# Window attention, causal attention, feed-forward and expert mixture over image tokens

A Trainium2 kernel in raw Bass, and a series of changes to it. Each change is traced through the code, then its result is given.

The kernel runs five stages over 4096 tokens, each in its own function with its own blocks, buffers and semaphores. window_attention loops twice over groups of four heads: the tensor engine projects eight chunks into PSUM, the scalar and vector engines evacuate them, gpsimd builds window sums, and 24 accumulators of kind A are finished by combine on the vector engine and sent to o_s by sync. Within that stage the semaphore o_ready starts at 1 through a small memset and rises by one per combine, and readers and writers of the shared buffers wait on its running count. The chunked stages after it go through over_chunks, which gives each of the eight chunks a slot e that alternates between 0 and 1. Causal attention, feed-forward and a two-expert mixture then work on tokens kept in SBUF, and the last stage writes out_tokens.

## The inputs

The reference program's inputs, by name, type and shape:

~~~text
x: float32 [1, 256, 64, 64]
L0_conv_Wq: float32 [256, 256]
L0_conv_Wk: float32 [256, 256]
L0_conv_Wv: float32 [256, 256]
L0_conv_Wout: float32 [256, 768]
L0_conv_bout: float32 [256]
L1_attn_Wq: float32 [256, 256]
L1_attn_bq: float32 [256]
L1_attn_Wk: float32 [256, 256]
L1_attn_bk: float32 [256]
L1_attn_Wv: float32 [256, 256]
L1_attn_bv: float32 [256]
L1_attn_W1: float32 [256, 256]
L1_attn_b1: float32 [256]
L1_attn_W2: float32 [256, 256]
L1_attn_b2: float32 [256]
L1_attn_g_ln: float32 [256]
L1_attn_beta_ln: float32 [256]
L1_attn_g_lnff: float32 [256]
L1_attn_beta_lnff: float32 [256]
L1_ffn_Wr: float32 [256, 8]
L1_ffn_br: float32 [8]
L1_ffn_W1: float32 [8, 256, 512]
L1_ffn_b1: float32 [8, 512]
L1_ffn_W2: float32 [8, 512, 256]
L1_ffn_b2: float32 [8, 256]
L1_ffn_gamma: float32 [256]
L1_ffn_beta: float32 [256]
~~~

## The kernel

This version passes the check below. Parts that the changes do not touch are left out, as marked.

~~~python
from contextlib import ExitStack
import numpy as np
import concourse.bass as bass
from concourse import mybir
P = 128
ALU = mybir.AluOpType
ACT = mybir.ActivationFunctionType
F32 = mybir.dt.float32
BF16 = mybir.dt.bfloat16
U32 = mybir.dt.uint32
AX_X = mybir.AxisListType.X
SIDE = 64
NTOK = SIDE * SIDE
DIM = 256
KC = DIM // P
HEADS = 8
HD = DIM // HEADS
GH = P // HD
NG = HEADS // GH
BLK = 8
NB = SIDE // BLK
REACH = (4, 2, 1)
NW = len(REACH)
CHUNK = BLK * SIDE
NCH = NTOK // CHUNK
TPC = CHUNK // P
# ... lines 27 to 37 left out
def window_masks():
    place, total = mask_columns()
    m = np.zeros((P, total), np.float32)
    b, r, c = (v.reshape(P, 1) for v in np.unravel_index(np.arange(P), (2, BLK, BLK)))
    for (kind, n, side), (at, width) in place.items():
        if kind == "A":
            qb, qr, qc = (v.reshape(1, -1) for v in np.unravel_index(np.arange(width), (2 * n + 2, BLK, BLK)))
            qx = (qb - n) * BLK + qc
            kx = b * BLK + c
            rows = r >= qr if side == 0 else r < qr
            ok = rows & (kx >= qx - n * BLK) & (kx < qx + n * BLK)
        else:
            qy, qc = (v.reshape(1, -1) for v in np.unravel_index(np.arange(width), (2 * n * BLK, BLK)))
            qb = qy // BLK - (n - 1)
            cols = c >= qc if side == 0 else c < qc
            ok = cols & (np.abs(qb - b) < n)
        m[:, at:at + width] = ok
    return m
def block_average():
# ... lines 57 to 59 left out
    return np.concatenate([avg, ones], 1).astype(np.float32)
def waits_apart(engine):
    engine.nop(nofuse=True)
def frame_plan():
# ... lines 64 to 80 left out
def window_attention(nc, x, wqkv, cmat, masks, o_s):
# ... lines 82 to 90 left out
    NU = len(units)
# ... lines 92 to 94 left out
    NT, NA = tiles_before[-1] // 2, len(plan)
    acc_tiles = [tiles_before[u + 1] // 2 for u in last_unit]
    NACC = NA // 2
    SLOTS, SB, LAG, BEHIND = 3, 4, 2, 4
    place, mcols = mask_columns()
    norm_units = [u for u, (a, t, h) in enumerate(units) if t is None]
    with ExitStack() as ctx:
        def sb(name, shape, dt=F32):
            return ctx.enter_context(nc.sbuf_tensor(name, shape, dt))
        def sem(name):
            return ctx.enter_context(nc.semaphore(name))
# ... lines 106 to 126 left out
        bank = ctx.enter_context(nc.psum_tensor("bank", [P, 8, 512], F32))
# ... lines 128 to 153 left out
        WIN_STEPS = [4, 6, 6]
        BOX_STEPS = 2 * (1 + 6) + 2 * (1 + 2)
# ... lines 156 to 161 left out
        def sigmoids(act, g, c):
            b = 4 * (c % 2)
            cols = slice(c * CHUNK, (c + 1) * CHUNK)
            act.wait_ge(proj_done, g * (6 * NCH) + 6 * c + 1)
            nc.scalar.activation(q[:, cols], bank[:, b, :], ACT.Sigmoid).then_inc(qk_made, 1)
            act.wait_ge(proj_done, g * (6 * NCH) + 6 * c + 2)
            nc.scalar.activation(k[:, cols], bank[:, b + 1, :], ACT.Sigmoid).then_inc(qk_made, 1)
            act.wait_ge(proj_done, g * (6 * NCH) + 6 * c + 6)
            nc.scalar.activation(side_sum[:, cols], bank[:, b + 2, :], ACT.Sigmoid).then_inc(ktok_made, 1)
        block = ctx.enter_context(nc.Block())
        @block.sync
        def _(sp):
            sp.dma_start(cm[:], cmat).then_inc(consts_in, 16)
            sp.dma_start(mask[:], masks).then_inc(consts_in, 16)
            for kc in range(KC):
                sp.dma_start(xg[:, kc, :], x[kc]).then_inc(x_first, 16)
            with sp.Fori(0, NG) as g:
                sp.wait_ge(o_ready, g * NACC + 1)
                sp.dma_start(wg[:], wqkv[bass.ds(g, 1)].rearrange("a p k n -> p (a k) n")).then_inc(w_in, 16)
                sp.wait_ge(gn_coef, 1)
                for kc in range(KC):
                    sp.dma_start(xg[:, kc, :], x[kc]).then_inc(x_in, 16)
                sp.wait_ge(v_ready, g + 1)
                for b in range(2):
                    for px in range(2):
                        vb_half = vb[64 * b:64 * b + 64].rearrange("p (Y X e) c -> p Y X e c", Y=NB // 2, e=2)
                        va_half = va[64 * px:64 * px + 64].rearrange("p (Y e X) c -> p Y e X c", e=2, X=NB // 2)
                        for yp in range(NB // 2):
                            sp.dma_start(vb_half[:, yp, :, px, :], va_half[:, yp, b, :, :]).then_inc(vb_in, 16)
                done = 0
                for a, (kind, w, i, tiles) in enumerate(plan):
                    if kind == "A":
                        done += 1
                        sp.wait_ge(o_ready, g * NACC + done + 1)
                        sp.dma_start(o_s[i, :, bass.ds(g * NW + w, 1), :], o_sb[:, (done - 1) % 2:(done - 1) % 2 + 1, :]
                                     ).then_inc(o_out[(done - 1) % 2], 16)
            for e in range(2):
                sp.wait_ge(o_out[e], 16 * NG * NACC // 2)
        @block.gpsimd
        def _(pool):
            with pool.Fori(0, NG) as g:
                pool.wait_ge(o_ready, g * NACC + 1)
                waits_apart(pool)
                nc.gpsimd.memset(scan_keep, 1.0).then_inc(keep_step, 1)
                pool.wait_ge(keep_step, 2 * g + 1)
                waits_apart(pool)
                nc.gpsimd.memset(scan_keep.rearrange("p (y x) -> p y x", x=SIDE)[:, :, 0:1], 0.0).then_inc(keep_step, 1)
                pool.wait_ge(qk_made, g * 2 * NCH + 2 * NCH)
                waits_apart(pool)
                for y in range(NB):
                    nc.gpsimd.tensor_copy(
# ... lines 213 to 221 left out
                def widen(out, src, along_y, reach):
                    nonlocal step
                    def part(v, lo, hi):
                        return v[:, lo:hi] if along_y else v[:, :, lo:hi]
                    waits_apart(pool)
                    nc.gpsimd.tensor_copy(out, src).then_inc(box_step, 1)
                    step += 1
# ... lines 229 to 241 left out
                for w, n in enumerate(REACH):
                    h = n * BLK
                    top = SIDE - 1
                    def difference(out, src, wait):
                        if wait is not None:
                            pool.wait_ge(win_step, wait)
                        waits_apart(pool)
                        nc.gpsimd.tensor_copy(out[:, 0:h + 1], src[:, h - 1:2 * h]).then_inc(win_step, 1)
                        if h < SIDE // 2:
# ... lines 251 to 261 left out
                    for y in range(NB):
                        nc.gpsimd.tensor_tensor(
                            qwk[:, y * CHUNK:(y + 1) * CHUNK].rearrange("p (X r c) -> p X r c", X=NB, c=BLK),
                            wk[:, :, BLK * y:BLK * y + BLK].rearrange("p (X c) r -> p X r c", c=BLK),
                            q[:, y * CHUNK:(y + 1) * CHUNK].rearrange("p (X r c) -> p X r c", X=NB, c=BLK),
                            ALU.mult).then_inc(qwk_ready, 1)
        @block.scalar
        def _(act):
            act.wait_ge(gn_step, 3)
            act.wait_ge(consts_set, 1)
            nc.scalar.activation(gn[:, 8:10], gn[:, 8:10], ACT.Sqrt, bias=eps_t[:, 0:1]).then_inc(gn_sqrt, 1)
            act.wait_ge(gn_coef, 1)
            with act.Fori(0, NG) as g:
# ... lines 275 to 283 left out
                sigmoids(act, g, NCH - 1)
                act.wait_ge(vn_step, g * 4 + 2)
                nc.scalar.activation(rv, rv, ACT.Sqrt).then_inc(v_sqrt, 1)
                act.wait_ge(scan_x, g + 1)
                nc.scalar.activation(dx, integral[:].rearrange("p (y x) -> p x y", x=SIDE), ACT.Copy
# ... lines 289 to 296 left out
                sides = 0
                for a, (kind, w, i, tiles) in enumerate(plan):
                    if kind != "B":
                        continue
                    act.wait_ge(weighed, g * NT + acc_tiles[a])
                    if i == 0 and w > 0:
                        act.wait_ge(o_ready, g * NACC + NB * w + 1)
                    sides += 1
                    nc.scalar.activation(
                        side_sum[:].rearrange("p (Y X n) -> p Y X n", Y=NB, X=NB)[:, :, i],
                        bank[:, acc_bank(a), :].rearrange("p (Y n) -> p Y n", Y=NB), ACT.Copy).then_inc(side_out, 1)
        @block.vector
        def _(dve):
            nc.vector.memset(eps_t[:, 0:1], 1e-5).then_inc(consts_set, 1)
            nc.vector.memset(eps_t[:, 1:2], 1e-5).then_inc(o_ready, 1)
            dve.wait_ge(x_first, 16 * KC)
            for kc in range(KC):
                for c in range(NCH):
                    last = nc.vector.bn_stats(stats[:, kc, c, :], xg[:, kc, c * CHUNK:(c + 1) * CHUNK])
            last.then_inc(gn_step, 1)
            dve.wait_ge(gn_step, 1)
# ... lines 318 to 322 left out
            var = gn[:, 0:4].rearrange("p (k s) -> p k s", s=2)[:, :, 1]
            nc.vector.tensor_tensor(gn[:, 4:6], mean, mean, ALU.mult).then_inc(gn_coef2, 1)
            dve.wait_ge(gn_coef2, 1)
            nc.vector.tensor_tensor(var, var, gn[:, 4:6], ALU.add).then_inc(gn_coef2, 1)
            dve.wait_ge(gn_psum, 1)
            nc.vector.tensor_copy(gn[:, 4:8], bank[:, 0, 0:4]).then_inc(gn_coef2, 1)
            dve.wait_ge(gn_coef2, 3)
            gm = gn[:, 4:8].rearrange("p (k s) -> p k s", s=2)
            nc.vector.tensor_tensor(gn[:, 10:12], gm[:, :, 0], gm[:, :, 0], ALU.mult).then_inc(gn_coef2, 1)
            dve.wait_ge(gn_coef2, 4)
            nc.vector.tensor_tensor(gn[:, 8:10], gm[:, :, 1], gn[:, 10:12], ALU.subtract).then_inc(gn_step, 1)
            dve.wait_ge(gn_sqrt, 1)
            nc.vector.reciprocal(gn[:, 8:10], gn[:, 8:10]).then_inc(gn_coef2, 1)
            dve.wait_ge(gn_coef2, 5)
            nc.vector.scalar_tensor_tensor(out=gn[:, 12:14], in0=gm[:, :, 0], scalar=-1.0, in1=gn[:, 8:10],
                                           op0=ALU.mult, op1=ALU.mult).then_inc(gn_coef, 1)
            with dve.Fori(0, NG) as g:
                for c in range(NCH):
                    b = 4 * (c % 2)
                    dve.wait_ge(proj_done, g * (6 * NCH) + 6 * c + 6)
                    nc.vector.tensor_copy(va[:, TPC * c:TPC * c + TPC, :].rearrange("p t c -> p (t c)"),
                                          bank[:, b + 3, :]).then_inc(v_copied, 1)
                dve.wait_ge(v_copied, NCH * (g + 1))
                vf = va[:].rearrange("p t c -> p (t c)")
                nc.vector.tensor_tensor(sq, vf, vf, ALU.mult).then_inc(vn_step, 1)
                dve.wait_ge(vn_step, g * 4 + 1)
                nc.vector.tensor_reduce(rv, sq.rearrange("p (n c) -> p n c", c=HD), AX_X, ALU.add
                                        ).then_inc(vn_step, 1)
                dve.wait_ge(k_raster, (g + 1) * NB)
                dve.wait_ge(keep_step, 2 * g + 2)
                nc.vector.tensor_tensor_scan(integral[:], scan_keep, integral[:], 0.0, ALU.mult, ALU.add
                                             ).then_inc(scan_x, 1)
                dve.wait_ge(v_sqrt, g + 1)
                nc.vector.tensor_scalar(rv, rv, 1e-12, None, ALU.max).then_inc(vn_step, 1)
                dve.wait_ge(vn_step, g * 4 + 3)
                nc.vector.reciprocal(rv, rv).then_inc(vn_step, 1)
                dve.wait_ge(vn_step, g * 4 + 4)
                vh = vf.rearrange("p (n c) -> p n c", c=HD)
                nc.vector.tensor_tensor(vh, vh, rv.unsqueeze(2).to_broadcast([P, 32 * GH, HD]), ALU.mult
                                        ).then_inc(v_ready, 1)
                dve.wait_ge(turned, g + 1)
                nc.vector.tensor_tensor_scan(integral[:], scan_keep, xg[:, 0, :], 0.0, ALU.mult, ALU.add
                                             ).then_inc(integral_made, 1)
                def combine(a, n_a):
                    kind, w, i, _ = plan[a]
                    cols = slice(i * CHUNK, (i + 1) * CHUNK)
                    dve.wait_ge(weighed, g * NT + acc_tiles[a])
                    dve.wait_ge(side_out, g * NACC + NB * (w + 1))
                    if n_a >= 2:
                        dve.wait_ge(o_out[n_a % 2], (g * (NACC // 2) + n_a // 2) * 16)
                    ob = both[:, :]
                    nc.vector.tensor_tensor(ob, bank[:, acc_bank(a), :], side_sum[:, cols], ALU.add
                                            ).then_inc(sum_step, 1)
                    dve.wait_ge(sum_step, g * NACC + n_a + 1)
                    dve.wait_ge(norm_step, g * NACC + n_a + 1)
                    nc.vector.tensor_tensor(
                        o_sb[:, n_a % 2, :].rearrange("p (r X c) -> p X r c", X=NB, c=BLK),
                        ob.rearrange("p (X r c) -> p X r c", X=NB, c=BLK),
                        rnorm[:, n_a % 2, :].rearrange("p (X r c) -> p X r c", X=NB, c=BLK), ALU.mult).then_inc(o_ready, 1)
                dve.wait_ge(integral_made, g + 1)
                combined = norms = 0
                a_accs = [a for a in range(NA) if plan[a][0] == "A"]
                for u, (a, t, hp) in enumerate(units):
                    kind, w, i, tiles = plan[a]
                    dve.wait_ge(scored, g * NU + u + 1)
                    if t is None:
                        if norms >= 2:
                            dve.wait_ge(o_ready, g * NACC + norms)
                        rn = rnorm[:, norms % 2, :]
                        norms += 1
                        nc.vector.tensor_scalar(rn, scores_at(u, 0, CHUNK), 1e-6, None, ALU.add
                                                ).then_inc(masked, 1)
                        dve.wait_ge(masked, g * NU + u + 1)
                        nc.vector.reciprocal(rn, rn).then_inc(norm_step, 1)
                    else:
                        side, key, pair, lo, hi = t
# ... lines 399 to 408 left out
                        m = m[:, off:off + cnt].unsqueeze(1).to_broadcast([P, 2, cnt])
                        nc.vector.tensor_tensor(dst, src, m, ALU.mult).then_inc(masked, 1)
                    if combined < len(a_accs) and u == min(last_unit[a_accs[combined]] + BEHIND, NU - 1):
                        combine(a_accs[combined], combined)
                        combined += 1
        @block.tensor
        def _(pe):
            pe.wait_ge(consts_in, 32)
            pe.wait_ge(gn_coef2, 2)
            nc.tensor.matmul(bank[:, 0, 0:4], cm[:, 0:P], gn[:, 0:4], start=True, stop=True).then_inc(gn_psum, 1)
            pe.wait_ge(gn_coef, 1)
            with pe.Fori(0, NG) as g:
                pe.wait_ge(w_in, 16 * (g + 1))
                pe.wait_ge(o_ready, g * NACC + 1)
                for c in range(NCH):
                    b = 4 * (c % 2)
                    pe.wait_ge(xg_ready, g * (KC * NCH) + KC * (c + 1))
                    if c >= 2:
                        pe.wait_ge(qk_made, g * 2 * NCH + 2 * (c - 1))
                        pe.wait_ge(ktok_made, g * NCH + c - 1)
                        pe.wait_ge(v_copied, g * NCH + c - 1)
                    for j in range(2):
                        for kc in range(KC):
                            mm = nc.tensor.matmul(bank[:, b + j, :], wg[:, kc, j * P:(j + 1) * P],
                                                  xg[:, kc, c * CHUNK:(c + 1) * CHUNK], start=(kc == 0), stop=(kc == KC - 1))
                        mm.then_inc(proj_done, 1)
                    for t in range(TPC):
                        for j in range(2):
                            for kc in range(KC):
                                mm = nc.tensor.matmul(bank[:, b + 2 + j, P * t:P * (t + 1)],
                                                      xg[:, kc, (TPC * c + t) * P:(TPC * c + t + 1) * P],
                                                      wg[:, kc, (2 + j) * P:(3 + j) * P],
                                                      start=(kc == 0), stop=(kc == KC - 1))
                        mm.then_inc(proj_done, 1)
                pe.wait_ge(v_ready, g + 1)
                pe.wait_ge(ktok_made, g * NCH + NCH)
                waits_apart(pe)
                for y in range(NB):
                    for xb in range(NB):
# ... lines 448 to 483 left out
                def open_acc(a):
                    kind, w, i, tiles = plan[a]
                    if a >= 2:
                        if plan[a - 2][0] == "B":
                            pe.wait_ge(side_out, g * NACC + sum(p[0] == "B" for p in plan[:a - 1]))
                        else:
                            pe.wait_ge(o_ready, g * NACC + sum(p[0] == "A" for p in plan[:a - 1]) + 1)
                    if kind == "B":
                        waits_apart(pe)
                        s = state_of[REACH[w]]
                        for y in range(NB):
                            for h in range(GH):
                                nc.tensor.matmul(head(bank, h)[:, acc_bank(a), BLK * BLK * y:BLK * BLK * (y + 1)],
# ... lines 497 to 522 left out
                    if u < NU:
                        score(u)
                    if u >= LAG:
                        weigh(u - LAG)
def over_chunks(engine, body):
    body(0, 0)
    body(1, 1)
    with engine.Fori(0, (NCH - 2) // 2) as m:
        body(m * 2 + 2, 0)
        body(m * 2 + 3, 1)
def tokens_and_projections(nc, o_s, xtok, wout, wq1, cols1, rows1, mem, t_s):
    with ExitStack() as ctx:
        def sem(name):
            return ctx.enter_context(nc.semaphore(name))
        ident, xln, qt, kt, v = mem["ident"], mem["xln"], mem["qt"], mem["kt"], mem["v"]
        cols, rows = mem["cols"], mem["rows"]
# ... lines 539 to 541 left out
        wo = ctx.enter_context(nc.sbuf_tensor("wo", [P, 6, DIM], F32))
        wp = ctx.enter_context(nc.sbuf_tensor("wp", [P, 3, KC, DIM], F32))
        tt = ctx.enter_context(nc.sbuf_tensor("tt", [P, 2, TPC, DIM], F32))
        xt = ctx.enter_context(nc.sbuf_tensor("xt", [P, KC, CHUNK], F32))
        xn = ctx.enter_context(nc.sbuf_tensor("xn", [P, TPC, DIM], F32))
        bn = ctx.enter_context(nc.sbuf_tensor("bn", [P, TPC, 6], F32))
        mv = ctx.enter_context(nc.sbuf_tensor("mv", [P, TPC, 2], F32))
        sd = ctx.enter_context(nc.sbuf_tensor("sd", [P, TPC], F32))
        bank = ctx.enter_context(nc.psum_tensor("bank2", [P, 8, 512], F32))
# ... lines 551 to 583 left out
        def _(pool):
            pool.wait_ge(w_in, 64)
            def body(c, e):
                pool.wait_ge(x_here[e], (c - e) * 8 + 16)
                xs = x_in[:, e]
                nc.gpsimd.tensor_tensor(xs, xs, rows[:, 0:1, :].to_broadcast([P, TPC, DIM]), ALU.add
                                        ).then_inc(x_biased, 1)
                pool.wait_ge(xln_made, c + 1)
                nc.gpsimd.tensor_copy(xln[:, bass.ds(c * TPC, TPC), :], xn[:]).then_inc(xln_kept, 1)
            over_chunks(pool, body)
        @block.vector
        def _(dve):
            def body(c, e):
# ... lines 597 to 608 left out
                dve.wait_ge(t_made, c * 2 + 2)
                waits_apart(dve)
                for t in range(TPC):
                    last = nc.vector.bn_stats(bn[:, t, :], tt[:, e, t, :])
                last.then_inc(ln_step, 1)
                dve.wait_ge(ln_step, c * 2 + 1)
                waits_apart(dve)
                for t in range(TPC):
                    last = nc.vector.bn_aggr(mv[:, t, :], bn[:, t, :])
                last.then_inc(ln_step, 1)
                if not first:
                    for b in range(2):
                        dve.wait_ge(v_done, c * 2 - 2 + b + 1)
                        vs = v[:, bass.ds(c * TPC - TPC + 2 * b, 2), :]
                        nc.vector.tensor_tensor(vs, bank[:, 2 + b, :].rearrange("p (t c) -> p t c", t=2),
                                                rows[:, 1:2, :].to_broadcast([P, 2, DIM]), ALU.add).then_inc(v_out, 1)
                dve.wait_ge(ln_sqrt, c + 1)
                nc.vector.reciprocal(sd[:], sd[:]).then_inc(ln_rec, 1)
                dve.wait_ge(ln_rec, c + 1)
                if not first:
# ... lines 629 to 635 left out
            for b in range(2):
                dve.wait_ge(v_done, NCH * 2 - 2 + b + 1)
                nc.vector.tensor_tensor(v[:, NCH * TPC - TPC + 2 * b:NCH * TPC - TPC + 2 * b + 2, :],
                                        bank[:, 2 + b, :].rearrange("p (t c) -> p t c", t=2),
                                        rows[:, 1:2, :].to_broadcast([P, 2, DIM]), ALU.add).then_inc(v_out, 1)
        @block.scalar
        def _(act):
            act.wait_ge(w_in, 64)
            def project_out(c):
                for j, dst in ((0, qt), (1, kt)):
                    for h in range(KC):
                        act.wait_ge(qk_done, c * 4 + 2 * j + h + 1)
                        nc.scalar.activation(dst[:, h, bass.ds(c * CHUNK, CHUNK)], bank[:, 4 + 2 * j + h, :],
                                             ACT.Identity, bias=cols[:, 2 * j + h:2 * j + h + 1]).then_inc(qk_out, 1)
            def body(c, e):
                first = isinstance(c, int) and c == 0
                act.wait_ge(ln_step, c * 2 + 2)
                if not first:
                    act.wait_ge(xln_made, c)
                nc.scalar.activation(sd[:], mv[:, :, 1], ACT.Sqrt, bias=mem["eps5"]).then_inc(ln_sqrt, 1)
                if not first:
                    project_out(c - 1)
                for h in range(KC):
                    act.wait_ge(turned, c * 2 + h + 1)
                    nc.scalar.activation(xt[:, h, :], bank[:, 2 + h, :], ACT.Copy).then_inc(xt_made, 1)
            over_chunks(act, body)
            project_out(NCH - 1)
# ... lines 663 to 701 left out
            def body(c, e):
                residual(c, e)
                if not isinstance(c, int) or c > 0:
                    project(c - 1)
                turn(c)
            over_chunks(pe, body)
            project(NCH - 1)
def causal_attention(nc, mem):
    ident, xln, qt, kt, v = mem["ident"], mem["xln"], mem["qt"], mem["kt"], mem["v"]
    NT = NTOK // P
    SCALE = 1.0 / np.sqrt(DIM)
# ... lines 713 to 715 left out
    SBANKS, PBANKS = 3, 2
    with ExitStack() as ctx:
        def sem(name):
            return ctx.enter_context(nc.semaphore(name))
        row = mem["spare"].rearrange("p (e n) -> p e n", e=2)
        pt = ctx.enter_context(nc.sbuf_tensor("pt", [P, 3, CHUNK], F32))
        top = ctx.enter_context(nc.sbuf_tensor("top", [P, 2, NCH + 2], F32))
        part = ctx.enter_context(nc.sbuf_tensor("part", [P, 2, NCH + 2], F32))
        causal = mem["causal"]
        bank = ctx.enter_context(nc.psum_tensor("bank3", [P, 8, 512], F32))
# ... lines 726 to 730 left out
        def _(dve):
            def keep(t):
                for j, n in enumerate(wide[t]):
# ... lines 734 to 737 left out
                    nc.vector.tensor_scalar(row[:, t % 2, j * CHUNK:j * CHUNK + n], bank[:, u % SBANKS, 0:n], 1.0, None,
                                            ALU.mult, ALU.max, accum_out=top[:, t % 2, j:j + 1]).then_inc(kept, 1)
                dve.wait_ge(kept, before[t + 1])
                nc.vector.tensor_reduce(top[:, t % 2, NCH:NCH + 1], top[:, t % 2, 0:chunks[t]], AX_X, ALU.max
# ... lines 742 to 745 left out
            def finish(t):
# ... lines 747 to 749 left out
                dve.wait_ge(sum_step, 2 * t + 1)
                nc.vector.reciprocal(part[:, t % 2, NCH + 1:NCH + 2], part[:, t % 2, NCH:NCH + 1]).then_inc(sum_step, 1)
                dve.wait_ge(sum_step, 2 * t + 2)
                dve.wait_ge(mixed_c, before[t + 1])
                nc.vector.scalar_tensor_tensor(out=xln[:, t, :], in0=bank[:, 5 + t % 2, 0:DIM],
                                               scalar=part[:, t % 2, NCH + 1:NCH + 2], in1=xln[:, t, :],
                                               op0=ALU.mult, op1=ALU.add).then_inc(out_made, 1)
            keep(0)
            for t in range(NT):
# ... lines 759 to 762 left out
        def _(act):
            def turn_out(u, n):
                act.wait_ge(p_turned, u + 1)
                if u >= 3:
                    act.wait_ge(mixed_c, u - 2)
                nc.scalar.activation(pt[:, u % 3, 0:n], bank[:, 3 + u % PBANKS, 0:n], ACT.Copy).then_inc(pt_made, 1)
            last = None
            for t in range(NT):
                act.wait_ge(top_ready, t + 1)
                if t >= 2:
                    act.wait_ge(out_made, t - 1)
                for j, n in enumerate(wide[t]):
                    u = before[t] + j
                    cut = row[:, t % 2, j * CHUNK:j * CHUNK + n]
                    nc.scalar.activation(cut, cut, ACT.Exp, scale=float(SCALE), bias=top[:, t % 2, NCH + 1:NCH + 2],
                                         accum_out=part[:, t % 2, j:j + 1]).then_inc(exped, 1)
                    if last is not None:
                        turn_out(*last)
                    last = (u, n)
            turn_out(*last)
# ... lines 783 to 806 left out
            def mix(t, j):
                u, n = before[t] + j, wide[t][j]
                pe.wait_ge(pt_made, u + 1)
                if j == 0 and t >= 2:
                    pe.wait_ge(out_made, t - 1)
                for i in range(n // P):
                    mm = nc.tensor.matmul(bank[:, 5 + t % 2, 0:DIM], pt[:, u % 3, i * P:(i + 1) * P],
                                          v[:, j * TPC + i, :], start=(j == 0 and i == 0),
                                          stop=(j == chunks[t] - 1 and i == n // P - 1))
                mm.then_inc(mixed_c, 1)
# ... lines 817 to 825 left out
def feed_forward(nc, mem, wff, t_s):
# ... lines 827 to 829 left out
    with ExitStack() as ctx:
        def sem(name):
            return ctx.enter_context(nc.semaphore(name))
        def sb(name, shape):
            return ctx.enter_context(nc.sbuf_tensor(name, shape, F32))
# ... lines 835 to 843 left out
        bank = ctx.enter_context(nc.psum_tensor("bank4", [P, 8, 512], F32))
# ... lines 845 to 852 left out
        def _(sp):
            sp.dma_start(wf[:], wff).then_inc(w_in, 16)
            def body(c, e):
                if not isinstance(c, int) or c >= 2:
                    sp.wait_ge(t2_made, c - 1)
                sp.dma_start(t_in[:, e], t_s[bass.ds(c, 1)].rearrange("a p t c -> p (a t) c")).then_inc(t_here[e], 16)
            over_chunks(sp, body)
        @block.gpsimd
        def _(pool):
            def body(c, e):
                pool.wait_ge(t_here[e], (c - e) * 8 + 16)
                nc.gpsimd.tensor_tensor(t_in[:, e], t_in[:, e], rows[:, 4:5, :].to_broadcast([P, TPC, DIM]), ALU.add
                                        ).then_inc(t_biased, 1)
                pool.wait_ge(n_made, c * 3 + 2)
                nc.gpsimd.tensor_tensor(n2, n2, rows[:, 3:4, :].to_broadcast([P, TPC, DIM]), ALU.mult
                                        ).then_inc(scaled, 1)
                pool.wait_ge(n_made, c * 3 + 3)
                nc.gpsimd.tensor_copy(y[:, bass.ds(c * TPC, TPC), :], n3).then_inc(n3_kept, 1)
            over_chunks(pool, body)
        @block.vector
        def _(dve):
            def norm(c, i, src, out):
                waits_apart(dve)
                for t in range(TPC):
                    last = nc.vector.bn_stats(bn[:, i, t, :], src(t))
                last.then_inc(ln_step, 1)
                dve.wait_ge(ln_step, c * 6 + 2 * i + 1)
                waits_apart(dve)
                for t in range(TPC):
                    last = nc.vector.bn_aggr(mv[:, i, t, :], bn[:, i, t, :])
                last.then_inc(ln_step, 1)
                dve.wait_ge(ln_sqrt, c * 3 + i + 1)
                nc.vector.reciprocal(sd[:, i, :], sd[:, i, :]).then_inc(ln_rec, 1)
                dve.wait_ge(ln_rec, c * 3 + i + 1)
                for t in range(TPC):
# ... lines 888 to 890 left out
            def body(c, e):
                first = isinstance(c, int) and c == 0
                if not first:
                    dve.wait_ge(t3_turned, c * 2)
                    dve.wait_ge(n3_kept, c)
                norm(c, 0, lambda t: y[:, bass.ds(c * TPC + t, 1), :], n1)
                for b in range(2):
                    dve.wait_ge(outer_done, c * 2 + b + 1)
                    nc.vector.tensor_tensor(n2[:, 2 * b:2 * b + 2], bank[:, 4 + b, :].rearrange("p (t c) -> p t c", t=2),
                                            rows[:, 2:3, :].to_broadcast([P, 2, DIM]), ALU.add).then_inc(h_made, 1)
                dve.wait_ge(h_made, c * 2 + 2)
                norm(c, 1, lambda t: n2[:, t, :], n2)
                dve.wait_ge(scaled, c + 1)
                dve.wait_ge(t_biased, c + 1)
                nc.vector.tensor_tensor(t2[:, bass.ds(c * TPC, TPC), :], n2, t_in[:, e], ALU.add).then_inc(t2_made, 1)
                dve.wait_ge(t2_made, c + 1)
                norm(c, 2, lambda t: t2[:, bass.ds(c * TPC + t, 1), :], n3)
# ... lines 908 to 911 left out
            def body(c, e):
                def root(i):
                    act.wait_ge(ln_step, c * 6 + 2 * i + 2)
                    nc.scalar.activation(sd[:, i, :], mv[:, i, :, 1], ACT.Sqrt, bias=mem["eps5"]).then_inc(ln_sqrt, 1)
                root(0)
                for h in range(KC):
                    act.wait_ge(turned, c * 2 + h + 1)
                    nc.scalar.activation(yt[:, h, :], bank[:, h, :], ACT.Identity, scale=cols[:, 4 + h:5 + h],
                                         bias=cols[:, 6 + h:7 + h]).then_inc(yt_made, 1)
                for h in range(KC):
                    act.wait_ge(inner_done, c * 2 + h + 1)
                    nc.scalar.activation(ht[:, h, :], bank[:, 2 + h, :], ACT.Relu, bias=cols[:, 8 + h:9 + h]
                                         ).then_inc(ht_made, 1)
                root(1)
                root(2)
                for h in range(KC):
                    act.wait_ge(t3_turned, c * 2 + h + 1)
                    nc.scalar.activation(t3t[:, h, bass.ds(c * CHUNK, CHUNK)], bank[:, 6 + h, :], ACT.Copy,
                                         accum_out=sums[:, h, bass.ds(c, 1)]).then_inc(t3t_made, 1)
# ... lines 931 to 963 left out
EXPERTS, TOP, INNER = 8, 2, 512
FT = INNER // P
CAPACITY = float(-(-NTOK * 5 // (4 * EXPERTS)))
def expert_mixture(nc, mem, wr, rows2, ew1, eb1, ew2, eb2, out):
# ... lines 968 to 970 left out
    with ExitStack() as ctx:
        def sem(name):
            return ctx.enter_context(nc.semaphore(name))
        def sb(name, shape, dt=F32):
            return ctx.enter_context(nc.sbuf_tensor(name, shape, dt))
# ... lines 976 to 989 left out
        bank = ctx.enter_context(nc.psum_tensor("bank5", [P, 8, 512], F32))
# ... lines 991 to 1005 left out
        def _(sp):
            sp.dma_start(wrs[:], wr).then_inc(wr_in, 16)
            sp.dma_start(r[0:1, 12, :], rows2).then_inc(wr_in, 16)
            sp.wait_ge(picked, 1)
            for x in range(TOP):
                expert = sp.value_load(pick[0:1, x:x + 1], min_val=0, max_val=EXPERTS - 1)
                sp.dma_start(w1[:, x], ew1[bass.ds(expert, 1)].rearrange("a p k f -> p (a k) f")).then_inc(experts_in, 16)
                sp.dma_start(b1[:, x], eb1[bass.ds(expert, 1)].rearrange("a p f -> p (a f)")).then_inc(experts_in, 16)
                sp.dma_start(w2[:, x], ew2[bass.ds(expert, 1)].rearrange("a p f c -> p (a f) c")).then_inc(experts_in, 16)
                sp.dma_start(b2[:, x, :], eb2[bass.ds(expert, 1)]).then_inc(experts_in, 16)
            def body(c, e):
                sp.wait_ge(o_made, c + 1)
                sp.dma_start(out[bass.ds(c, 1)].rearrange("a p t c -> p (a t) c"), outs[:, e]).then_inc(o_out[e], 16)
            over_chunks(sp, body)
            for e in range(2):
                sp.wait_ge(o_out[e], 16 * NCH // 2)
        @block.gpsimd
        def _(pool):
            nc.gpsimd.memset(ones[:], 1.0).then_inc(ones_set, 1)
            pool.wait_ge(b2_made, 1)
            def body(c, e):
                xs = x3[:, bass.ds(c * TPC, TPC), :]
                nc.gpsimd.tensor_tensor(xs, xs, b2b[:].unsqueeze(1).to_broadcast([P, TPC, DIM]), ALU.add
                                        ).then_inc(x3_biased, 1)
                ts = t2[:, bass.ds(c * TPC, TPC), :]
                nc.gpsimd.tensor_tensor(ts, ts, rows[:, 6:7, :].to_broadcast([P, TPC, DIM]), ALU.add
                                        ).then_inc(t2_biased, 1)
                pool.wait_ge(n_made, c + 1)
                nc.gpsimd.tensor_tensor(outs[:, e], outs[:, e], rows[:, 5:6, :].to_broadcast([P, TPC, DIM]), ALU.mult
                                        ).then_inc(scaled, 1)
            over_chunks(pool, body)
        @block.vector
        def _(dve):
# ... lines 1039 to 1043 left out
            step(nc.vector.tensor_reduce(mean[:], sums, AX_X, ALU.add))
            nc.vector.tensor_scalar(mean[:], mean[:], 1.0 / NTOK, None, ALU.mult).then_inc(mean_step, 1)
            dve.wait_ge(logit_done, 1)
            dve.wait_ge(wr_in, 32)
            step(nc.vector.tensor_tensor(logits, bank[0:1, 0, 0:EXPERTS], r[0:1, 12, :], ALU.add))
            for i, src in enumerate((logits, sc1)):
                step(nc.vector.tensor_reduce(topm, src, AX_X, ALU.max))
                nc.vector.tensor_scalar(negm, topm, -1.0, None, ALU.mult).then_inc(exp_ask, 1)
                dve.wait_ge(r_exp, i + 1)
                step(nc.vector.reciprocal(topr, tops))
# ... lines 1054 to 1080 left out
            def body(c, e):
# ... lines 1082 to 1087 left out
                z = outs[:, e]
                for b in range(2):
                    dve.wait_ge(mix_done, c * 2 + b + 1)
                    nc.vector.tensor_tensor(z[:, 2 * b:2 * b + 2], bank[:, 4 + 2 * e + b, :].rearrange("p (t c) -> p t c", t=2),
                                            x3[:, bass.ds(c * TPC + 2 * b, 2), :], ALU.add).then_inc(z_made, 1)
                dve.wait_ge(z_made, c * 2 + 2)
                waits_apart(dve)
                for t in range(TPC):
                    last = nc.vector.bn_stats(bn[:, t, :], z[:, t, :])
                last.then_inc(ln_step, 1)
                dve.wait_ge(ln_step, c * 2 + 1)
                waits_apart(dve)
                for t in range(TPC):
                    last = nc.vector.bn_aggr(mv[:, t, :], bn[:, t, :])
                last.then_inc(ln_step, 1)
                dve.wait_ge(ln_sqrt, c + 1)
                nc.vector.reciprocal(sd[:], sd[:]).then_inc(ln_rec, 1)
                dve.wait_ge(ln_rec, c + 1)
                for t in range(TPC):
# ... lines 1107 to 1110 left out
                dve.wait_ge(t2_biased, c + 1)
                nc.vector.tensor_tensor(z, z, t2[:, bass.ds(c * TPC, TPC), :], ALU.add).then_inc(o_made, 1)
            over_chunks(dve, body)
        @block.scalar
# ... lines 1115 to 1129 left out
            def body(c, e):
                gelus(c, e)
                if not isinstance(c, int) or c > 0:
                    root(c - 1)
# ... lines 1134 to 1141 left out
        def _(pe):
# ... lines 1143 to 1161 left out
                        for kc in range(KC):
                            mm = nc.tensor.matmul(bank[:, f, :], w1[:, x, kc, P * f:P * f + P],
                                                  x3t[:, kc, bass.ds(c * CHUNK, CHUNK)], start=(kc == 0), stop=(kc == KC - 1))
                        mm.then_inc(inner_done, 1)
            def mix(c, e):
                pe.wait_ge(gelu_done, c * (TOP * FT) + TOP * FT)
                if not isinstance(c, int) or c > 0:
                    pe.wait_ge(z_made, c * 2)
                for t in range(TPC):
                    for x in range(TOP):
                        for f in range(FT):
                            mm = nc.tensor.matmul(bank[:, 4 + 2 * e + t // 2, DIM * (t % 2):DIM * (t % 2) + DIM],
                                                  hts[:, e, x, f, t * P:(t + 1) * P], w2[:, x, f, :],
                                                  start=(x == 0 and f == 0), stop=(x == TOP - 1 and f == FT - 1))
                    if t % 2:
                        mm.then_inc(mix_done, 1)
            def body(c, e):
                inner(c)
                if not isinstance(c, int) or c > 0:
                    mix(c - 1, 1 - e)
            over_chunks(pe, body)
            mix(NCH - 1, 1)
def hybrid_layers(nc, ap, out):
    o_s = nc.dram_tensor("o_scratch", (NCH, P, NG * NW, CHUNK), F32).ap()
    t_s = nc.dram_tensor("t_scratch", (NCH, P, TPC, DIM), F32).ap()
    window_attention(nc, ap["x"], ap["wqkv"], ap["cmat"], ap["masks"], o_s)
    with ExitStack() as ctx:
        def sb(name, shape, dt=F32):
            return ctx.enter_context(nc.sbuf_tensor(name, shape, dt))
# ... lines 1191 to 1201 left out
        consts = ctx.enter_context(nc.semaphore("consts2"))
        with nc.Block() as block:
            @block.sync
            def _(sp):
                sp.dma_start(square[:], ap["square"]).then_inc(consts, 16)
                sp.dma_start(mem["causal"], ap["causal"]).then_inc(consts, 16)
                sp.wait_ge(consts, 32)
        tokens_and_projections(nc, o_s, ap["xtok"], ap["wout"], ap["wq1"], ap["cols1"], ap["rows1"], mem, t_s)
        causal_attention(nc, mem)
        feed_forward(nc, mem, ap["wff"], t_s)
        expert_mixture(nc, mem, ap["wr"], ap["br"], ap["ew1"], ap["eb1"], ap["ew2"], ap["eb2"], out)
def layouts(i):
    def bfloat16(a):
        return (a.astype(np.float32).view(np.uint32) >> 16).astype(np.uint16)
    def halves(w):
        return w.reshape(KC, P, -1).transpose(1, 0, 2)
    def groups(w):
        return w.T.reshape(KC, P, NG, P).transpose(2, 1, 0, 3)
    def by_half(b):
        return b.reshape(KC, P).T
# ... lines 1222 to 1225 left out
    square = np.concatenate([np.eye(P), np.full((P, 1), 1e-5)], 1).astype(np.float32)
    return {
        "x": x.reshape(KC, P, NB, BLK, NB, BLK).transpose(0, 1, 2, 4, 3, 5).reshape(KC, P, NTOK),
        "xtok": x.T.reshape(NCH, TPC, P, DIM).transpose(0, 2, 1, 3),
        "wqkv": np.concatenate([q, k, k, v], -1),
        "cmat": block_average(),
        "masks": bfloat16(window_masks()),
        "square": square,
        "causal": bfloat16(np.concatenate([np.eye(P, dtype=np.float32), upper], 1)),
        "wout": i["L0_conv_Wout"].T.reshape(NW, NG, P, DIM).transpose(2, 1, 0, 3).reshape(P, NG * NW, DIM),
        "wq1": np.stack([halves(i[a + n].T) for n in ("Wq", "Wk", "Wv")], 1),
        "wff": np.stack([halves(i[a + n].T) for n in ("W1", "W2")], 1),
        "cols1": np.concatenate([by_half(i[a + n]) for n in ("bq", "bk", "g_ln", "beta_ln", "b1")], 1),
        "rows1": np.stack([i["L0_conv_bout"], i[a + "bv"], i[a + "b2"], i[a + "g_lnff"], i[a + "beta_lnff"],
                           i[f + "gamma"], i[f + "beta"]]),
# ... lines 1241 to 1247 left out
def kernel(**inputs):
    import concourse.bacc as bacc
    from concourse.bass_utils import run_bass_kernel_spmd
    laid = {n: np.ascontiguousarray(a) for n, a in layouts({n: np.asarray(a) for n, a in inputs.items()}).items()}
    nc = bacc.Bacc("TRN2", target_bir_lowering=False, num_devices=1)
    ap = {n: nc.dram_tensor("in_" + n, a.shape, mybir.dt.from_np(a.dtype), kind="ExternalInput").ap()
          for n, a in laid.items()}
    out = nc.dram_tensor("out_tokens", (NCH, P, TPC, DIM), F32, kind="ExternalOutput").ap()
    for n in ("masks", "causal"):
        ap[n] = ap[n].bitcast(BF16)
    hybrid_layers(nc, ap, out)
    r = run_bass_kernel_spmd(nc, [{"in_" + n: a for n, a in laid.items()}], core_ids=[0])
    got = r.results[0]["out_tokens"]
    return got.transpose(0, 2, 1, 3).reshape(NTOK, DIM).T.reshape(1, DIM, SIDE, SIDE)
~~~

## The check

Each version is built for the chip and then run in the instruction-level simulator with its race detector on. The run must end, and the outputs must be finite and agree with the reference within bounds. A version can fail by a data race (a PSUM bank conflict among them), a semaphore race, a deadlock, NaN or inf, wrong values, a read of memory that it has not written, or a refusal by the build. The simulator fills memory that was never written with NaN and refuses most reads of bytes that still belong to an earlier tile.

## Change 1, to the kernel above

~~~diff
--- before.py
+++ after.py
@@ -387,7 +387,7 @@
                     dve.wait_ge(scored, g * NU + u + 1)
                     if t is None:
                         if norms >= 2:
-                            dve.wait_ge(o_ready, g * NACC + norms)
+                            dve.wait_ge(o_ready, g * NACC + norms - 1)
                         rn = rnorm[:, norms % 2, :]
                         norms += 1
                         nc.vector.tensor_scalar(rn, scores_at(u, 0, CHUNK), 1e-6, None, ALU.add
@@ -419,7 +419,7 @@
             pe.wait_ge(gn_coef, 1)
             with pe.Fori(0, NG) as g:
                 pe.wait_ge(w_in, 16 * (g + 1))
-                pe.wait_ge(o_ready, g * NACC + 1)
+                pe.wait_ge(o_ready, g * NACC)
                 for c in range(NCH):
                     b = 4 * (c % 2)
                     pe.wait_ge(xg_ready, g * (KC * NCH) + KC * (c + 1))
~~~

The change lowers by one the o_ready count awaited before a half of rnorm is rewritten, and the count the tensor engine awaits at the top of each group. Two things are to be checked: whether combine has finished reading the half of rnorm that tensor_scalar rewrites, and whether the previous group's last combine has finished reading bank before the first projection matmuls write it.

The half `rnorm[:, norms % 2, :]` was last read by the closing `tensor_tensor` of combine number norms - 2. The memset on `eps_t[:, 1:2]` puts o_ready at 1, so that combine brings it to `g * NACC + norms`, and the lowered wait is met one combine sooner. Reader and writer share the vector queue, however. In the kernel above this queue waited here for the count that only its own combine supplies, and that kernel ends, so the combine is issued ahead of the `tensor_scalar`. The `tensor_scalar` also stands behind `dve.wait_ge(scored, g * NU + u + 1)`, and the tensor engine scores a unit only after `masked` of the unit SLOTS earlier, which the vector engine increments behind that combine. The read precedes the overwrite.

At the top of group g, `pe.wait_ge(o_ready, g * NACC)` is met by the memset and all but the last combine of the group before. Directly ahead of it stands `pe.wait_ge(w_in, 16 * (g + 1))`. Sync issues that wg load only after `sp.wait_ge(o_ready, g * NACC + 1)`, which counts every combine. The first projection matmul therefore follows the last read of bank.

Verdict: it passes the check.

Result: the version passed the check.

## Change 2, to the kernel above

~~~diff
--- before.py
+++ after.py
@@ -176,9 +176,10 @@
             for kc in range(KC):
                 sp.dma_start(xg[:, kc, :], x[kc]).then_inc(x_first, 16)
             with sp.Fori(0, NG) as g:
-                sp.wait_ge(o_ready, g * NACC + 1)
+                sp.wait_ge(proj_done, g * (6 * NCH))
                 sp.dma_start(wg[:], wqkv[bass.ds(g, 1)].rearrange("a p k n -> p (a k) n")).then_inc(w_in, 16)
                 sp.wait_ge(gn_coef, 1)
+                sp.wait_ge(o_ready, g * NACC)
                 for kc in range(KC):
                     sp.dma_start(xg[:, kc, :], x[kc]).then_inc(x_in, 16)
                 sp.wait_ge(v_ready, g + 1)
@@ -192,7 +193,7 @@
                 for a, (kind, w, i, tiles) in enumerate(plan):
                     if kind == "A":
                         done += 1
-                        sp.wait_ge(o_ready, g * NACC + done + 1)
+                        sp.wait_ge(o_ready, g * NACC + done)
                         sp.dma_start(o_s[i, :, bass.ds(g * NW + w, 1), :], o_sb[:, (done - 1) % 2:(done - 1) % 2 + 1, :]
                                      ).then_inc(o_out[(done - 1) % 2], 16)
             for e in range(2):
@@ -200,7 +201,7 @@
         @block.gpsimd
         def _(pool):
             with pool.Fori(0, NG) as g:
-                pool.wait_ge(o_ready, g * NACC + 1)
+                pool.wait_ge(o_ready, g * NACC)
                 waits_apart(pool)
                 nc.gpsimd.memset(scan_keep, 1.0).then_inc(keep_step, 1)
                 pool.wait_ge(keep_step, 2 * g + 1)
@@ -300,7 +301,7 @@
                         continue
                     act.wait_ge(weighed, g * NT + acc_tiles[a])
                     if i == 0 and w > 0:
-                        act.wait_ge(o_ready, g * NACC + NB * w + 1)
+                        act.wait_ge(o_ready, g * NACC + NB * w)
                     sides += 1
                     nc.scalar.activation(
                         side_sum[:].rearrange("p (Y X n) -> p Y X n", Y=NB, X=NB)[:, :, i],
@@ -487,7 +488,7 @@
                         if plan[a - 2][0] == "B":
                             pe.wait_ge(side_out, g * NACC + sum(p[0] == "B" for p in plan[:a - 1]))
                         else:
-                            pe.wait_ge(o_ready, g * NACC + sum(p[0] == "A" for p in plan[:a - 1]) + 1)
+                            pe.wait_ge(o_ready, g * NACC + sum(p[0] == "A" for p in plan[:a - 1]))
                     if kind == "B":
                         waits_apart(pe)
                         s = state_of[REACH[w]]
@@ -1211,8 +1212,7 @@
         feed_forward(nc, mem, ap["wff"], t_s)
         expert_mixture(nc, mem, ap["wr"], ap["br"], ap["ew1"], ap["eb1"], ap["ew2"], ap["eb2"], out)
 def layouts(i):
-    def bfloat16(a):
-        return (a.astype(np.float32).view(np.uint32) >> 16).astype(np.uint16)
+    from ml_dtypes import bfloat16
     def halves(w):
         return w.reshape(KC, P, -1).transpose(1, 0, 2)
     def groups(w):
~~~

The change lowers several o_ready waits by one, keeps the o_ready memset, makes the wg load wait on proj_done, and takes bfloat16 from ml_dtypes. Two things are to be checked: whether each half of o_sb is fully written by its combine before the DMA to o_s reads it, and whether combine has read its bank before open_acc lets matmuls overwrite it.

The memset on `eps_t[:, 1:2]` raises o_ready to 1 before any combine runs. A combine adds 1 when it has written its half of o_sb, so the first one in group 0 brings the count to 2. For done = 1, `sp.wait_ge(o_ready, g * NACC + done)` asks for 1, which is already there. Sync's wait before that is `sp.wait_ge(v_ready, g + 1)`, and the sixteen vb_in copies in between are issued without any wait.

On the vector queue v_ready comes before the second scan and the whole unit loop, and combine 0 also needs side_out at NB = 8. The DMA to o_s thus reads `o_sb[:, 0:1, :]` before combine has stored anything there.

In open_acc, the combine of an A entry `plan[a - 2]` brings o_ready to one more than the lowered count, so the wait no longer covers its read of bank. Whether other waits still cover it does not decide the run: the tensor engine waits for the same v_ready count and comes to this point only after opening `plan[a - 2]`. The read of unwritten o_sb is met first.

Verdict: it reads memory that it has not written, or goes out of bounds.

Result: the version read memory that it had not written, or went out of bounds.

~~~text
RuntimeError: Attempt to read data for sbuf tensor tail (id: 13) accessed memory that's uninitialized
~~~

## Change 3, to the kernel above

~~~diff
--- before.py
+++ after.py
@@ -872,12 +872,10 @@
         @block.vector
         def _(dve):
             def norm(c, i, src, out):
-                waits_apart(dve)
                 for t in range(TPC):
                     last = nc.vector.bn_stats(bn[:, i, t, :], src(t))
                 last.then_inc(ln_step, 1)
                 dve.wait_ge(ln_step, c * 6 + 2 * i + 1)
-                waits_apart(dve)
                 for t in range(TPC):
                     last = nc.vector.bn_aggr(mv[:, i, t, :], bn[:, i, t, :])
                 last.then_inc(ln_step, 1)
@@ -1091,12 +1089,10 @@
                     nc.vector.tensor_tensor(z[:, 2 * b:2 * b + 2], bank[:, 4 + 2 * e + b, :].rearrange("p (t c) -> p t c", t=2),
                                             x3[:, bass.ds(c * TPC + 2 * b, 2), :], ALU.add).then_inc(z_made, 1)
                 dve.wait_ge(z_made, c * 2 + 2)
-                waits_apart(dve)
                 for t in range(TPC):
                     last = nc.vector.bn_stats(bn[:, t, :], z[:, t, :])
                 last.then_inc(ln_step, 1)
                 dve.wait_ge(ln_step, c * 2 + 1)
-                waits_apart(dve)
                 for t in range(TPC):
                     last = nc.vector.bn_aggr(mv[:, t, :], bn[:, t, :])
                 last.then_inc(ln_step, 1)
~~~

The change removes the waits_apart calls before the bn_stats and bn_aggr loops in feed_forward's norm and in expert_mixture. Two things are to be checked: whether the build accepts the preceding waits with the first bn_stats directly behind them, its source in norm addressed by a run-time c, and whether every bn_aggr reads bn only after the bn_stats that wrote it has finished.

waits_apart is `engine.nop(nofuse=True)`, which carries no wait count and no increment. Without it, norm's first `bn_stats` follows `dve.wait_ge(n3_kept, c)`, the h_made wait or the t2_made wait directly, and its source can be `y[:, bass.ds(c * TPC + t, 1), :]`. The same body already holds this form: `dve.wait_ge(scaled, c + 1)` and `dve.wait_ge(t_biased, c + 1)`, both with run-time counts, stand directly before a `tensor_tensor` that writes `t2[:, bass.ds(c * TPC, TPC), :]` on the same engine. The build takes register counts followed by a register-addressed operand.

TPC is 4, and the fourth `bn_stats` carries `last.then_inc(ln_step, 1)`. Each norm adds 2 and each chunk 6, so `dve.wait_ge(ln_step, c * 6 + 2 * i + 1)` is met only by this norm's statistics; in expert_mixture a chunk adds 2 and the wait is `c * 2 + 1`. The Trainium skill (PSUM — Partial Sum Buffer) calls the vector queue strict FIFO and ties an attached increment to completion, while a nop signals none. All four statistics are finished before `bn_aggr` reads bn, and these waits remain.

Verdict: it passes the check.

Result: the version passed the check.

## Change 4, on top of change 1

~~~diff
--- before.py
+++ after.py
@@ -176,9 +176,10 @@
             for kc in range(KC):
                 sp.dma_start(xg[:, kc, :], x[kc]).then_inc(x_first, 16)
             with sp.Fori(0, NG) as g:
-                sp.wait_ge(o_ready, g * NACC + 1)
+                sp.wait_ge(proj_done, g * (6 * NCH))
                 sp.dma_start(wg[:], wqkv[bass.ds(g, 1)].rearrange("a p k n -> p (a k) n")).then_inc(w_in, 16)
                 sp.wait_ge(gn_coef, 1)
+                sp.wait_ge(o_ready, g * NACC)
                 for kc in range(KC):
                     sp.dma_start(xg[:, kc, :], x[kc]).then_inc(x_in, 16)
                 sp.wait_ge(v_ready, g + 1)
@@ -192,7 +193,7 @@
                 for a, (kind, w, i, tiles) in enumerate(plan):
                     if kind == "A":
                         done += 1
-                        sp.wait_ge(o_ready, g * NACC + done + 1)
+                        sp.wait_ge(o_ready, g * NACC + done)
                         sp.dma_start(o_s[i, :, bass.ds(g * NW + w, 1), :], o_sb[:, (done - 1) % 2:(done - 1) % 2 + 1, :]
                                      ).then_inc(o_out[(done - 1) % 2], 16)
             for e in range(2):
@@ -200,7 +201,7 @@
         @block.gpsimd
         def _(pool):
             with pool.Fori(0, NG) as g:
-                pool.wait_ge(o_ready, g * NACC + 1)
+                pool.wait_ge(o_ready, g * NACC)
                 waits_apart(pool)
                 nc.gpsimd.memset(scan_keep, 1.0).then_inc(keep_step, 1)
                 pool.wait_ge(keep_step, 2 * g + 1)
@@ -300,7 +301,7 @@
                         continue
                     act.wait_ge(weighed, g * NT + acc_tiles[a])
                     if i == 0 and w > 0:
-                        act.wait_ge(o_ready, g * NACC + NB * w + 1)
+                        act.wait_ge(o_ready, g * NACC + NB * w)
                     sides += 1
                     nc.scalar.activation(
                         side_sum[:].rearrange("p (Y X n) -> p Y X n", Y=NB, X=NB)[:, :, i],
@@ -308,7 +309,6 @@
         @block.vector
         def _(dve):
             nc.vector.memset(eps_t[:, 0:1], 1e-5).then_inc(consts_set, 1)
-            nc.vector.memset(eps_t[:, 1:2], 1e-5).then_inc(o_ready, 1)
             dve.wait_ge(x_first, 16 * KC)
             for kc in range(KC):
                 for c in range(NCH):
@@ -487,7 +487,7 @@
                         if plan[a - 2][0] == "B":
                             pe.wait_ge(side_out, g * NACC + sum(p[0] == "B" for p in plan[:a - 1]))
                         else:
-                            pe.wait_ge(o_ready, g * NACC + sum(p[0] == "A" for p in plan[:a - 1]) + 1)
+                            pe.wait_ge(o_ready, g * NACC + sum(p[0] == "A" for p in plan[:a - 1]))
                     if kind == "B":
                         waits_apart(pe)
                         s = state_of[REACH[w]]
@@ -526,10 +526,10 @@
                         weigh(u - LAG)
 def over_chunks(engine, body):
     body(0, 0)
-    body(1, 1)
     with engine.Fori(0, (NCH - 2) // 2) as m:
+        body(m * 2 + 1, 1)
         body(m * 2 + 2, 0)
-        body(m * 2 + 3, 1)
+    body(NCH - 1, 1)
 def tokens_and_projections(nc, o_s, xtok, wout, wq1, cols1, rows1, mem, t_s):
     with ExitStack() as ctx:
         def sem(name):
@@ -1165,8 +1165,7 @@
                         mm.then_inc(inner_done, 1)
             def mix(c, e):
                 pe.wait_ge(gelu_done, c * (TOP * FT) + TOP * FT)
-                if not isinstance(c, int) or c > 0:
-                    pe.wait_ge(z_made, c * 2)
+                pe.wait_ge(z_made, c * 2)
                 for t in range(TPC):
                     for x in range(TOP):
                         for f in range(FT):
@@ -1211,8 +1210,7 @@
         feed_forward(nc, mem, ap["wff"], t_s)
         expert_mixture(nc, mem, ap["wr"], ap["br"], ap["ew1"], ap["eb1"], ap["ew2"], ap["eb2"], out)
 def layouts(i):
-    def bfloat16(a):
-        return (a.astype(np.float32).view(np.uint32) >> 16).astype(np.uint16)
+    from ml_dtypes import bfloat16
     def halves(w):
         return w.reshape(KC, P, -1).transpose(1, 0, 2)
     def groups(w):
@@ -1229,9 +1227,9 @@
         "xtok": x.T.reshape(NCH, TPC, P, DIM).transpose(0, 2, 1, 3),
         "wqkv": np.concatenate([q, k, k, v], -1),
         "cmat": block_average(),
-        "masks": bfloat16(window_masks()),
+        "masks": window_masks().astype(bfloat16),
         "square": square,
-        "causal": bfloat16(np.concatenate([np.eye(P, dtype=np.float32), upper], 1)),
+        "causal": np.concatenate([np.eye(P, dtype=np.float32), upper], 1).astype(bfloat16),
         "wout": i["L0_conv_Wout"].T.reshape(NW, NG, P, DIM).transpose(2, 1, 0, 3).reshape(P, NG * NW, DIM),
         "wq1": np.stack([halves(i[a + n].T) for n in ("Wq", "Wk", "Wv")], 1),
         "wff": np.stack([halves(i[a + n].T) for n in ("W1", "W2")], 1),
@@ -1253,8 +1251,6 @@
     ap = {n: nc.dram_tensor("in_" + n, a.shape, mybir.dt.from_np(a.dtype), kind="ExternalInput").ap()
           for n, a in laid.items()}
     out = nc.dram_tensor("out_tokens", (NCH, P, TPC, DIM), F32, kind="ExternalOutput").ap()
-    for n in ("masks", "causal"):
-        ap[n] = ap[n].bitcast(BF16)
     hybrid_layers(nc, ap, out)
     r = run_bass_kernel_spmd(nc, [{"in_" + n: a for n, a in laid.items()}], core_ids=[0])
     got = r.results[0]["out_tokens"]
~~~

The change drops the memset that incremented o_ready, lowers the remaining o_ready waits, gates wg on proj_done, re-pairs over_chunks, and builds masks with ml_dtypes. Two things are to be checked: whether every o_ready wait counts exactly the combine calls its buffer depends on, and whether the previous group's projection matmuls have all read wg before it is reloaded.

o_ready now starts at 0, and combine n_a of group g brings it to `g * NACC + n_a + 1`. The output DMA waits for `g * NACC + done`, which is combine done - 1, the one that fills its half of o_sb. The rnorm wait `g * NACC + norms - 1` names combine norms - 2, the half's last reader. In open_acc the number of A entries in `plan[:a - 1]` includes `plan[a - 2]`. `g * NACC + NB * w` covers all windows before w, and `g * NACC`, in sync before xg, in gpsimd and in the tensor engine, covers the whole previous group. At g = 0 it is 0, so nothing stalls at the start.

In each chunk proj_done rises by 2 for the `range(2)` pair and by 4 for the TPC token tiles: 6, hence `6 * NCH` = 48 per group. `sp.wait_ge(proj_done, g * (6 * NCH))` is met only by the final matmul of the previous group. The Trainium skill (TensorE: Matmul & The Clock Gate) has matmuls complete in program order, so every reader of wg is done before the reload.

Verdict: it passes the check.

Result: the version passed the check.

## Change 5, to the kernel above

~~~diff
--- before.py
+++ after.py
@@ -526,10 +526,10 @@
                         weigh(u - LAG)
 def over_chunks(engine, body):
     body(0, 0)
-    body(1, 1)
     with engine.Fori(0, (NCH - 2) // 2) as m:
+        body(m * 2 + 1, 1)
         body(m * 2 + 2, 0)
-        body(m * 2 + 3, 1)
+    body(NCH - 1, 1)
 def tokens_and_projections(nc, o_s, xtok, wout, wq1, cols1, rows1, mem, t_s):
     with ExitStack() as ctx:
         def sem(name):
@@ -1165,8 +1165,7 @@
                         mm.then_inc(inner_done, 1)
             def mix(c, e):
                 pe.wait_ge(gelu_done, c * (TOP * FT) + TOP * FT)
-                if not isinstance(c, int) or c > 0:
-                    pe.wait_ge(z_made, c * 2)
+                pe.wait_ge(z_made, c * 2)
                 for t in range(TPC):
                     for x in range(TOP):
                         for f in range(FT):
~~~

The change re-pairs over_chunks so that chunk 1 runs inside the loop and the last chunk after it, and makes mix wait on z_made unconditionally. Two things are to be checked: whether waits guarded by isinstance(c, int) have valid, reachable counts when chunk 1 comes as a run-time c, and whether slot e and its semaphores x_here, t_here and o_out match each chunk.

NCH is 8, so the loop makes three trips and the order is 0, then (1, 2), (3, 4), (5, 6), then 7. Chunk 1 now arrives as `m * 2 + 1`, and guards of the form `not isinstance(c, int) or c >= 2` let it through. In feed_forward that reaches `sp.wait_ge(t2_made, c - 1)`, whose count is 0 at c = 1 and is met at once. Guards with `c > 0` let chunk 1 through both as a number and as a run-time value. In mix the call for chunk 0 now comes with a run-time value, and `pe.wait_ge(z_made, c * 2)` asks for 0; z_made gains 2 per chunk, so later calls ask for exactly the chunks already mixed.

The slot passed with chunk c is c % 2 throughout: 1 with 1, 0 with 2, 1 with 7. For x_here and t_here the count `(c - e) * 8 + 16` gives 16, 32, 48, 64 on the successive chunks of a slot, 16 per load. Each o_out receives four stores, 64, which equals `16 * NCH // 2`.

Verdict: it passes the check.

Result: the version passed the check.
